# A change to a kernel

A Trainium2 kernel in raw Bass. Each change is traced through the code before it is run; then its result is given, and at the end why.

## The inputs

From the reference program:

~~~python
kernel_name = 'mk_macaron_d4_jaxref_r8_6fdff7'
~~~

The reference program's inputs, by name, type and shape:

~~~text
L0_attn_inputs: float32 [16, 256, 128]
L0_attn_key_param_tokens: float32 [512, 128]
L0_attn_value_param_tokens: float32 [512, 128]
L0_ffn_router_w: float32 [8, 128]
L0_ffn_w1: float32 [8, 256, 128]
L0_ffn_b1: float32 [8, 256]
L0_ffn_w2: float32 [8, 128, 256]
L0_ffn_b2: float32 [8, 128]
L1_attn_Wq: float32 [128, 128]
L1_attn_bq: float32 [128]
L1_attn_Wk: float32 [128, 128]
L1_attn_bk: float32 [128]
L1_attn_Wv: float32 [128, 128]
L1_attn_bv: float32 [128]
L1_attn_Wo: float32 [128, 128]
L1_attn_bo: float32 [128]
L1_ffn_Wr: float32 [128, 2]
L1_ffn_br: float32 [2]
L1_ffn_Wg: float32 [128, 8]
L1_ffn_bg: float32 [8]
L1_ffn_W1: float32 [8, 128, 512]
L1_ffn_b1: float32 [8, 512]
L1_ffn_W2: float32 [8, 512, 128]
L1_ffn_b2: float32 [8, 128]
L1_ffn_D1: float32 [128, 512]
L1_ffn_d1b: float32 [512]
L1_ffn_D2: float32 [512, 128]
L1_ffn_d2b: float32 [128]
L2_attn_Wq: float32 [128, 128]
L2_attn_Wk: float32 [128, 128]
L2_attn_Wv: float32 [128, 128]
L2_attn_Wo: float32 [128, 128]
L2_ffn_router_weight: float32 [16, 128]
L2_ffn_router_bias: float32 [16]
L2_ffn_w_gate: float32 [16, 64, 128]
L2_ffn_w_up: float32 [16, 64, 128]
L2_ffn_w_down: float32 [16, 128, 64]
L3_attn_Wq: float32 [128, 128]
L3_attn_Wk: float32 [128, 128]
L3_attn_Wv: float32 [128, 128]
L3_ffn_W1: float32 [512, 128]
L3_ffn_b1: float32 [512]
L3_ffn_W2: float32 [128, 512]
L3_ffn_b2: float32 [128]
~~~

## The kernel

This version passes the check below. Parts that the changes do not touch are left out, as marked.

~~~python
from contextlib import ExitStack
import numpy as np
import concourse.bass as bass
from concourse import mybir
F32 = mybir.dt.float32
F32R = mybir.dt.float32r
U32 = mybir.dt.uint32
BF16 = mybir.dt.bfloat16
ALU = mybir.AluOpType
ACT = mybir.ActivationFunctionType
AX = mybir.AxisListType
P = 128
D = 128
B, T = 16, 256
TOK = B * T
CH = 512
NT = CH // P
NC = TOK // CH
# ... lines 19 to 29 left out
GLU = dict(kind="glu", name="glu", n=8, ne=8, act=ACT.Silu, route="grouped", coef=0.5)
# ... lines 31 to 34 left out
def columns(parts):
    at, out = 0, {}
    for name, width in parts:
        out[name] = (at, width)
        at += width
    return out, at
# ... lines 41 to 43 left out
WB_COLS, WB_N = columns([("w1", 36 * D), ("w2", 36 * D)])
WA_COLS, WA_N = columns([("gate", 8 * D), ("up", 8 * D), ("down", 8 * D), ("router2", D), ("sel2", 8 * D),
                         ("wq2", D), ("wk2", D), ("wv2", D), ("wo2", D),
                         ("wq3", D), ("wk3", D), ("wv3", D), ("pad", D)])
W3_N = 8 * D
B_PIECE = WB_N // (3 * NC)
A_PIECE = WA_N // NC
assert B_PIECE * 3 * NC == WB_N and A_PIECE * NC == WA_N
C_COLS, C_N = columns([("ident", P), ("iota", 16), ("bias2", 16), ("b1_0", 16), ("b2_0", 8),
# ... lines 53 to 66 stand in the diff
        def sb(name, shape, dt=F32):
            return ctx.enter_context(nc.sbuf_tensor(name, shape, dt))
        def sem(name):
            return ctx.enter_context(nc.semaphore(name))
        x = sb("x", [P, TOK])
        z_hi, z_lo = sb("z_hi", [P, 2, CH], F32R), sb("z_lo", [P, 2, CH], F32R)
# ... lines 73 to 89 left out
        h_hi, h_lo = sb("h_hi", [P, 3, CH], F32R), sb("h_lo", [P, 3, CH], F32R)
        gain = sb("gain", [P, 2, CH])
        scaled = sb("scaled", [P, 2, CH])
        yT = sb("yT", [P, CH])
        z_tok = sb("z_tok", [P, NT, D])
        stats = sb("stats", [P, NT, 6])
# ... lines 96 to 110 left out
        cs = sb("cs", [P, NT, 32])
# ... lines 112 to 117 left out
        cT = sb("cT", [32, 2, CH], F32R)
# ... lines 119 to 132 left out
        bank = [ctx.enter_context(nc.psum_tensor(f"bank{i}", [P, CH], F32)) for i in range(8)]
        h_bank = [bank[0], bank[1], bank[4]]
        y_bank = [bank[2], bank[3]]
        gain_bank = bank[5]
# ... lines 137 to 147 left out
        z_done, zT_done, zhi_done, zlo_done = sem("z_done"), sem("zT_done"), sem("zhi_done"), sem("zlo_done")
        logits_done, lgT_done, back_done = sem("logits_done"), sem("lgT_done"), sem("back_done")
        route_step, exp_done, csT_done, cT_done = sem("route_step"), sem("exp_done"), sem("csT_done"), sem("cT_done")
        up_done, act_done = sem("up_done"), sem("act_done")
        hi_by_act, hi_by_dve, lo_done = sem("hi_by_act"), sem("hi_by_dve"), sem("lo_done")
        gain_mm, gain_done = sem("gain_mm"), sem("gain_done")
        y_done, scaled_done = sem("y_done"), sem("scaled_done")
        added = sem("added")
        yT_done, turned, x_done = sem("yT_done"), sem("turned"), sem("x_done")
# ... lines 157 to 163 left out
        glu_mm, silu_done, glu_uv, glu_h, glu_hi, glu_lo, glu_y = [sem(n) for n in (
# ... lines 165 to 171 left out
        def wait(eng, s, value):
            if isinstance(value, int) and value <= 0:
                return
            eng.wait_ge(s, value)
# ... lines 176 to 182 left out
        PAIRS = [before(L, lambda y: y["n"] if y["kind"] == "glu" else 0) for L in range(NL + 1)]
        GLUS = [before(L, lambda y: 1 if y["kind"] == "glu" else 0) for L in range(NL + 1)]
        PATS = [before(L, lambda y: 1 if y["kind"] == "pattention" else 0) for L in range(NL + 1)]
# ... lines 186 to 188 left out
        class Job:
            def __init__(self, L, c, u, pair=0):
                self.L, self.c, self.u, self.pair, self.y = L, c, u, pair, layers[L]
                self.J = L * NC + c
                self.R = ROUTED[L] + c
                n, ne = self.y["n"], self.y["ne"]
                self.tiles = TILES[L] + c * n
                self.half_tiles = TILES[L] // 2 + c * (n // 2)
                self.experts = EXPERTS[L] + c * ne
                self.gains = GAINS[L] + c * ne
                self.adds = ADDS[L] + c * (ne - 1)
                self.rsteps = RSTEPS[L] + c * R_STEPS.get(self.y["route"], 0)
        def job_first(job):
            return isinstance(job.c, int) and job.c == 0
# ... lines 203 to 211 stand in the diff
            return job.tiles
        def behind(job, prev, k, lag):
            if k >= lag:
                return job, k - lag
            if joined(job):
                return prev, prev.y["n"] + k - lag
            return None, 0
        def tail(job, after, lag):
            return 0 if after is not None and joined(after) else lag
        YT = [before(L, lambda y: 0 if y["kind"] == "ffn" and y["route"] else 1) for L in range(NL + 1)]
        def each_job(eng, main):
            for L in range(NL):
                def pair(c0, number):
                    for u in range(2):
                        c = c0 + u
                        job = Job(L, c, u, number)
                        if u == 1:
                            prev = Job(L, c0, 0)
                        elif isinstance(c0, int) and c0 == 0:
                            prev = Job(L - 1, NC - 1, 1) if L else None
                        else:
                            prev = Job(L, c0 - 1, 1)
                        if prev is not None and prev.y["kind"] == "retention":
                            prev = None
                        if isinstance(c, int) and c == NC - 1:
                            after = Job(L + 1, 0, 0) if L + 1 < NL else None
                        else:
                            after = Job(L, c + 1, 1 - u)
                        main(job, prev, after)
                pair(0, 0)
                with eng.Fori(1, NC // 2 - 1) as i:
                    pair(i * 2, i)
                pair(NC - 2, NC // 2 - 1)
        def hook_names(after):
            names = list(HOOKS) if after is not None else ["fin"]
            return names if after is None or after.y["route"] else names[:5]
# ... lines 248 to 251 left out
            return out
        def attention_hooks(job, after):
            groups = SEQ * job.y["heads"] // job.y["per"]
            names = hook_names(after)
            return spread(names[:5], groups), names[5:]
# ... lines 257 to 264 stand in the diff
            return out
        def weights(job, part, k):
            name = job.y["name"]
            if name == "ff0":
                a = W0_COLS[f"{part}_{k // 2}"][0] + (k % 2) * P
                return w0_hi[:, a:a + P], w0_lo[:, a:a + P]
            if name == "ff3":
                a = (0 if part == "w1" else 512) + k * P
                return w3_hi[:, a:a + P], w3_lo[:, a:a + P]
            if name == "ff1":
                a = WB_COLS[part][0] + k * P
                return wb_hi[:, a:a + P], wb_lo[:, a:a + P]
            raise ValueError(name)
# ... lines 278 to 296 left out
        def _(sp):
# ... lines 298 to 303 left out
            for i, (src, at, n) in enumerate(FIRST):
                if i >= 2:
                    sp.wait_ge(first_piece_split, i - 1)
                sp.dma_start(stage[:, i % 2, 0:n], {"ws": ws, "w0": w0}[src][:, at:at + n]).then_inc(first_piece_in[i % 2], 16)
# ... lines 308 to 329 left out
        def _(pool):
# ... lines 331 to 338 left out
            def rstd_of(job):
                pool.wait_ge(mean_done, job.J + 1)
                nc.gpsimd.tensor_tensor(var_eps[:, :], mean_var[:, :, 1], eps[:, :], ALU.add).then_inc(eps_added, 1)
                pool.wait_ge(eps_added, job.J + 1)
                wait(pool, z_done, job.J)
                nc.gpsimd.tensor_tensor(rstd[:, :], var_eps[:, :], minus_half[:, :], ALU.pow).then_inc(rstd_done, 1)
            def split_piece(number, slot, of_slot, hi, lo, n):
                w = stage[:, slot, 0:n]
                pool.wait_ge(piece_in[slot], of_slot * 16)
# ... lines 348 to 350 left out
            def weights_ahead(job):
                if job.L < 3 and NL > 3:
                    at = bass.ds(job.J * B_PIECE, B_PIECE)
                    split_piece(job.J, job.u, (job.L * NC // 2) + job.pair + 1, wb_hi[:, at], wb_lo[:, at], B_PIECE)
                if job.L == 5 and NL > 6:
                    at = bass.ds(job.c * A_PIECE, A_PIECE)
                    split_piece(job.c + 3 * NC, job.u, (3 * NC // 2) + job.pair + 1, wa_hi[:, at], wa_lo[:, at], A_PIECE)
            def add_expert(job, e):
# ... lines 359 to 369 stand in the diff
                    per = y["n"] // y["ne"]
                    hooks = hooks_at(job, after, TILE_AT)
                    for k in range(y["n"] + tail(job, after, 3)):
                        of, tile = behind(job, prev, k, 3)
                        if y["route"] and of is not None and tile % per == per - 1 and tile >= per:
                            add_expert(of, tile // per)
                        if k < y["n"] and "stats" in hooks[k]:
# ... lines 377 to 379 left out
                elif y["kind"] == "pattention":
                    pool.wait_ge(pa_squares, (PATS[job.L] + job.c) * NT + NT)
                    nc.gpsimd.tensor_tensor(norm[:, :], norm[:, :], per_key[:, :], ALU.mult).then_inc(pa_mean, 1)
                    pool.wait_ge(pa_mean, PATS[job.L] + job.c + 1)
                    nc.gpsimd.tensor_tensor(norm[:, :], norm[:, :], minus_half[:, :], ALU.pow).then_inc(pa_norm, 1)
                    if after is not None:
                        rstd_of(after)
                    weights_ahead(job)
                elif y["kind"] == "attention":
                    keys_of_heads(job, after)
                elif y["kind"] == "retention":
# ... lines 391 to 401 stand in the diff
            def keys_of_heads(job, after):
                y = job.y
                groups = SEQ * y["heads"] // y["per"]
                hooks, late_hooks = attention_hooks(job, after)
                G = GROUPS[job.L] + job.c * groups
# ... lines 407 to 409 left out
                for g in range(groups):
                    if y["heads"] > 1:
# ... lines 412 to 417 left out
                        nc.gpsimd.tensor_tensor(gain[:, g % 2, :].rearrange("p (h t) -> p h t", h=2), pool_k, hm,
                                                ALU.mult).then_inc(at_keys, 1)
# ... lines 420 to 424 left out
        def _(act):
            def hook(h, after):
                if h == "zsplit":
                    act.wait_ge(zT_done, after.J + 1)
                    nc.scalar.activation(z_hi[:, after.u, :], turn_bank[:, :], ACT.Copy).then_inc(zhi_done, 1)
                elif h == "logitsT":
                    act.wait_ge(logits_done, after.R + 1)
                    bias = {"ff0": "rb0", "ff1": "rb1", "glu": "rb2"}[after.y["name"]]
                    nc.scalar.activation(lgT[0:32, :], route_bank[0:32, :], ACT.Identity,
                                         bias=const(bias, 32)).then_inc(lgT_done, 1)
                elif h == "rx":
                    route = after.y["route"]
                    w = R_WIDTH[route]
                    act.wait_ge(route_step, after.rsteps + R_BEFORE_EXP[route])
                    src = lg if route == "grouped" else masked
                    nc.scalar.activation(ex[:, :, 0:w], src[:, :, 0:w],
                                         ACT.Sigmoid if route == "grouped" else ACT.Exp).then_inc(exp_done, 1)
                elif h == "cT":
                    act.wait_ge(csT_done, after.R + 1)
                    nc.scalar.activation(cT[:, after.u, :], route_bank[0:32, :], ACT.Copy).then_inc(cT_done, 1)
            def tile(job, k):
# ... lines 446 to 448 left out
                m = slot(job, k)
                bias = const({"ff0": "b1_0", "ff1": "b1_1", "ff3": "b1_3"}[y["name"]], P, k, k + 1)
                nc.scalar.activation(hidden[:, m, :], h_bank[m][:, :], y["act"], bias=bias).then_inc(act_done, 1)
                if k % 2 == 0:
                    act.wait_ge(act_done, job.tiles + k + 1)
# ... lines 454 to 461 stand in the diff
                    per = y["n"] // y["ne"]
                    hooks = hooks_at(job, after, TILE_AT)
                    for k in range(y["n"] + tail(job, after, 2)):
                        if k < y["n"]:
                            tile(job, k)
                        of, at = behind(job, prev, k, 2)
                        if y["route"] and of is not None and at % per == 0:
                            gain_of(of, at // per)
                        if k < y["n"]:
                            for h in hooks[k]:
                                hook(h, after)
                elif y["kind"] == "pattention":
                    n0 = PATS[job.L] + job.c
                    hooks = spread(hook_names(after), 6)
                    for h in hooks[0]:
                        hook(h, after)
                    for t in range(NT):
                        act.wait_ge(pa_logits, n0 * NT + t + 1)
                        if t == 0:
                            wait(act, pa_norm, n0)
                            wait(act, pa_turned, n0 * NT)
                            wait(act, pa_gelu, n0 * NT)
# ... lines 484 to 487 left out
                    act.wait_ge(pa_norm, n0 + 1)
                    for t in range(NT):
                        nc.scalar.activation(pat_rows(t), bank[t][:, :], ACT.Gelu, scale=norm[:, t:t + 1]).then_inc(pa_gelu, 1)
                    for k in range(4):
                        act.wait_ge(pa_turned, n0 * NT + k + 1)
                        nc.scalar.activation(h_hi[:, k % 3, :], bank[4 + k % 2][:, :], ACT.Copy).then_inc(pa_hi, 1)
# ... lines 494 to 502 left out
                elif y["kind"] == "retention":
                    if job_first(job):
                        act.wait_ge(yT_done, YT[job.L])
                    act.wait_ge(rt_proj, job.c * 3 + 1)
                    wait(act, rt_kv, job.c)
                    nc.scalar.activation(gain[:, 0, :], bank[0][:, :], ACT.Copy).then_inc(rt_keys, 1)
                    act.wait_ge(rt_proj, job.c * 3 + 2)
                    nc.scalar.activation(h_hi[:, 0, :], bank[1][:, :], ACT.Copy).then_inc(rt_vhi, 1)
                    act.wait_ge(rt_proj, job.c * 3 + 3)
                    nc.scalar.activation(queries[:, bass.ds(job.c * CH, CH)], bank[2][:, :], ACT.Copy).then_inc(rt_queries, 1)
                    for h in hook_names(after):
                        hook(h, after)
                elif y["kind"] == "glu":
                    n0 = PAIRS[job.L] + job.c * y["n"]
# ... lines 517 to 536 stand in the diff
            def attention(job, after):
                y = job.y
                heads, per = y["heads"], y["per"]
                groups = SEQ * heads // per
                A = ATTS[job.L] + job.c
                G = GROUPS[job.L] + job.c * groups
                hooks, late_hooks = attention_hooks(job, after)
# ... lines 544 to 546 left out
                for i, name in enumerate(("bq", "bk")):
# ... lines 548 to 550 left out
                    if heads > 1:
                        nc.scalar.activation(scaled[:, i, :], bank[i][:, :], ACT.Identity, bias=const(name)).then_inc(at_qk, 1)
                    else:
                        nc.scalar.activation(scaled[:, i, :], bank[i][:, :], ACT.Copy).then_inc(at_qk, 1)
                def turned_out(g):
                    act.wait_ge(at_turned, G + g + 1)
                    wait(act, at_pv, G + g - 1)
                    nc.scalar.activation(turned_p[:, g % 2, 0:2 * per * P], bank[4][:, 0:2 * per * P], ACT.Copy).then_inc(at_out_a, 1)
                for g in range(groups):
# ... lines 560 to 565 left out
                    for qb in range(2):
                        for h in range(per):
                            keys = (qb + 1) * P
                            at = h * P if qb == 0 else per * P + h * 2 * P
# ... lines 570 to 580 left out
                wait(act, turned, job.J)
                nc.scalar.activation(yT[:, :], bank[7][:, :], ACT.Copy).then_inc(at_raw, 1)
                act.wait_ge(at_back, A + 1)
                nc.scalar.activation(h_hi[:, 0, :], bank[5][:, :], ACT.Copy).then_inc(at_hi, 1)
# ... lines 585 to 592 left out
        def _(dve):
            routing = []
            def hook(h, prev, after):
                if h == "fin" and prev is not None:
                    dve.wait_ge(turned, prev.J + 1)
                    at = bass.ds(prev.c * CH, CH)
                    nc.vector.scalar_tensor_tensor(out=x[:, at], in0=turn_bank[:, :], scalar=prev.y["coef"],
                                                   in1=x[:, at], op0=ALU.mult, op1=ALU.add).then_inc(x_done, 1)
                elif h == "stats":
                    if after.L:
                        wait(dve, x_done, after.J - NC + 1)
                    elif isinstance(after.c, int) and after.c == 0:
                        dve.wait_ge(first_in, 16)
                    else:
                        dve.wait_ge(rest_in, 16)
                    wait(dve, mean_done, after.J)
                    for t in range(NT):
                        ins = nc.vector.bn_stats(stats[:, t, :], x[:, bass.ds(after.c * CH + t * D, D)])
                    ins.then_inc(stats_done, 1)
                    dve.wait_ge(stats_done, after.J + 1)
                    wait(dve, z_done, after.J)
                    carry_wait()
                    for t in range(NT):
                        ins = nc.vector.bn_aggr(mean_var[:, t, :], stats[:, t, :])
                    ins.then_inc(mean_done, 1)
                elif h == "z":
                    dve.wait_ge(rstd_done, after.J + 1)
                    wait(dve, zT_done, after.J)
                    for t in range(NT):
                        ins = nc.vector.tensor_scalar(z_tok[:, t, :], x[:, bass.ds(after.c * CH + t * D, D)],
                                                      mean_var[:, t, 0:1], rstd[:, t:t + 1], ALU.subtract, ALU.mult)
                    ins.then_inc(z_done, 1)
                elif h == "zsplit":
                    dve.wait_ge(zhi_done, after.J + 1)
                    nc.vector.tensor_tensor(z_lo[:, after.u, :], turn_bank[:, :], z_hi[:, after.u, :].bitcast(F32),
                                            ALU.subtract).then_inc(zlo_done, 1)
                elif h == "r1":
                    route_first(after)
                elif h == "r2a":
                    routing.append(route_second(after))
                    next(routing[-1])
                elif h in ("r2b", "r2c"):
                    next(routing[-1])
                elif h == "r2d":
                    assert next(routing[-1], None) is None
# ... lines 638 to 676 left out
            def route_second(job):
# ... lines 678 to 732 left out
                wait(dve, csT_done, job.R)
                nc.vector.tensor_copy(cs[:, :, 0:16], cs_r[:, :, :].bitcast(F32))
                step(nc.vector.tensor_tensor(cs[:, :, 16:32], cw[:, :, :], cs_r[:, :, :].bitcast(F32), ALU.subtract))
                assert count[0] == R_STEPS[kind], (kind, count[0])
            def tile(job, k):
                m = slot(job, k)
                if k % 2 == 0:
                    dve.wait_ge(hi_by_act, job.half_tiles + k // 2 + 1)
                else:
                    dve.wait_ge(act_done, job.tiles + k + 1)
                    nc.vector.tensor_copy(h_hi[:, m, :], hidden[:, m, :]).then_inc(hi_by_dve, 1)
                    dve.wait_ge(hi_by_dve, job.half_tiles + k // 2 + 1)
                nc.vector.tensor_tensor(h_lo[:, m, :], hidden[:, m, :], h_hi[:, m, :].bitcast(F32),
                                        ALU.subtract).then_inc(lo_done, 1)
            def scale_expert(job, e):
                y = job.y
                dve.wait_ge(y_done, job.experts + e + 1)
# ... lines 750 to 764 stand in the diff
                    per = y["n"] // y["ne"]
                    hooks = hooks_at(job, after, TILE_AT)
                    for k in range(y["n"] + tail(job, after, 3)):
                        if k < y["n"]:
                            tile(job, k)
                        of, at = behind(job, prev, k, 3)
                        if of is not None and at % per == per - 1:
                            scale_expert(of, at // per)
                        if k < y["n"]:
                            for h in hooks[k]:
                                hook(h, prev, after)
                elif y["kind"] == "pattention":
                    n0 = PATS[job.L] + job.c
                    hooks = spread(hook_names(after), 6)
# ... lines 779 to 781 left out
                    for k in range(4):
                        dve.wait_ge(pa_hi, n0 * NT + k + 1)
                        nc.vector.tensor_tensor(h_lo[:, k % 3, :], bank[4 + k % 2][:, :], h_hi[:, k % 3, :].bitcast(F32),
                                                ALU.subtract).then_inc(pa_lo, 1)
                        for h in hooks[2 + k]:
                            hook(h, prev, after)
                    dve.wait_ge(pa_y, n0 + 1)
                    wait(dve, turned, job.J)
                    nc.vector.tensor_copy(yT[:, :], bank[0][:, :]).then_inc(yT_done, 1)
                elif y["kind"] == "attention":
# ... lines 792 to 794 left out
                elif y["kind"] == "retention":
                    retention(job, prev, after)
                elif y["kind"] == "glu":
                    n0 = PAIRS[job.L] + job.c * y["n"]
                    hooks = hooks_at(job, after)
                    for k in range(y["n"]):
# ... lines 801 to 816 stand in the diff
                                        ALU.subtract).then_inc(glu_lo, 1)
            def ternary_weights():
                count = [0]
                def step(ins):
                    count[0] += 1
# ... lines 822 to 824 left out
                step(nc.vector.tensor_scalar(w_size[:, 2:4], bank[7][:, 0:2], 1.0 / (4 * D * D), 1e-8, ALU.mult, ALU.max))
                nc.vector.tensor_scalar(w_size[:, 4:6], w_size[:, 2:4], 0.5, None, ALU.mult)
                step(nc.vector.tensor_scalar(w_size[:, 6:8], w_size[:, 2:4], -0.5, None, ALU.mult))
                for m in range(2):
# ... lines 829 to 831 left out
                    at = slice(512 * m, 512 * (m + 1))
# ... lines 833 to 840 left out
            def retention(job, prev, after):
# ... lines 842 to 846 left out
                nc.vector.tensor_tensor(h_lo[:, 0, :], bank[1][:, :], h_hi[:, 0, :].bitcast(F32), ALU.subtract).then_inc(rt_vlo, 1)
# ... lines 848 to 850 left out
                nc.vector.tensor_tensor(scaled[:, 0, :], bank[3][:, :], gain[:, 0, :], ALU.mult).then_inc(rt_kv, 1)
                dve.wait_ge(rt_kv, c + 1)
                for b in range(SEQ):
                    nc.vector.tensor_tensor(moments[:, 0, :], moments[:, 0, :], scaled[:, 0, b * T:(b + 1) * T],
                                            ALU.add).then_inc(rt_moment, 1)
# ... lines 856 to 860 left out
            def retention_end(job):
                nc.vector.tensor_tensor_scan(states[:, 1:T], decay[:, 1:T], moments[:, 0, 1:T], 0.0,
                                             ALU.mult, ALU.add).then_inc(rt_scan, 1)
# ... lines 864 to 869 left out
                with dve.Fori(0, NC) as c:
                    J = job.L * NC + c
                    at = bass.ds(c * CH, CH)
                    dve.wait_ge(turned, J)
                    nc.vector.tensor_tensor(yT[:, :].rearrange("p (b t) -> p b t", b=SEQ),
                                            queries[:, at].rearrange("p (b t) -> p b t", b=SEQ),
                                            states_t[:, :].rearrange("p (o t) -> p o t", o=1).broadcast_to([P, SEQ, T]),
                                            ALU.mult).then_inc(yT_done, 1)
                    dve.wait_ge(turned, J + 1)
                    nc.vector.tensor_tensor(x[:, at], turn_bank[:, :], x[:, at], ALU.add).then_inc(x_done, 1)
            def attention(job, prev, after):
# ... lines 881 to 885 left out
                hooks, late_hooks = attention_hooks(job, after)
                scale = float(D // heads) ** -0.5
                values, turned_p = attention_buffers(job)
# ... lines 889 to 953 left out
            for i, (src, at, n) in enumerate(FIRST):
                hi, lo = {"ws": (ws_hi, ws_lo), "w0": (w0_hi, w0_lo)}[src]
                dve.wait_ge(first_piece_in[i % 2], 16 * (i // 2 + 1))
                nc.vector.tensor_copy(hi[:, at:at + n], stage[:, i % 2, 0:n]).then_inc(first_piece_hi, 1)
# ... lines 958 to 964 left out
            last = Job(NL - 1, NC - 1, 1)
            hook("fin", last, None)
        @block.tensor
        def _(pe):
            def product(out, w, z, start, stop):
                (w_hi, w_lo), (a_hi, a_lo) = w, z
                nc.tensor.matmul(out, w_hi, a_hi, start=start, stop=False)
                nc.tensor.matmul(out, w_hi, a_lo, start=False, stop=False)
                return nc.tensor.matmul(out, w_lo, a_hi, start=False, stop=stop)
            def hook(h, prev, after):
                if h == "fin" and prev is not None:
                    if prev.y["kind"] == "ffn" and prev.y["route"]:
                        pe.wait_ge(added, prev.adds + prev.y["ne"] - 1)
                    else:
                        pe.wait_ge(yT_done, YT[prev.L] + prev.c + 1)
                    pe.wait_ge(zlo_done, prev.J + (3 if after is not None else 1 if job_is_last(prev) else 2))
                    for t in range(NT):
                        ins = nc.tensor.transpose(turn_bank[:, t * P:(t + 1) * P], yT[:, t * P:(t + 1) * P], ident)
                    ins.then_inc(turned, 1)
                elif h == "zT":
                    pe.wait_ge(z_done, after.J + 1)
                    if after.y["kind"] == "retention" and not job_first(after):
                        pe.wait_ge(x_done, after.L * NC - (isinstance(after.c, int) and after.c == 1))
                    else:
                        wait(pe, x_done, after.J - 2)
                    for t in range(NT):
                        ins = nc.tensor.transpose(turn_bank[:, t * P:(t + 1) * P], z_tok[:, t, :], ident)
                    ins.then_inc(zT_done, 1)
                elif h == "logits":
                    pe.wait_ge(zlo_done, after.J + 1)
                    wait(pe, cT_done, after.R)
                    product(route_bank[:, :], router(after), z_of(after), True, True).then_inc(logits_done, 1)
                elif h == "back":
                    pe.wait_ge(const_ready, 1)
                    pe.wait_ge(lgT_done, after.R + 1)
                    for t in range(NT):
                        ins = nc.tensor.transpose(route_bank[:, t * P:(t + 1) * P], lgT[:, t * P:(t + 1) * P], ident)
                    ins.then_inc(back_done, 1)
                elif h == "cs":
                    pe.wait_ge(route_step, after.rsteps + R_STEPS[after.y["route"]])
                    for t in range(NT):
                        ins = nc.tensor.transpose(route_bank[0:32, t * P:(t + 1) * P], cs[:, t, :], ident)
                    ins.then_inc(csT_done, 1)
            def z_of(job):
                return z_hi[:, job.u, :], z_lo[:, job.u, :]
            def up(job, k):
                first_piece(job, k)
                wait(pe, act_done, tile_before(job, k))
                product(h_bank[slot(job, k)][:, :], weights(job, "w1", k), z_of(job), True, True).then_inc(up_done, 1)
# ... lines 1014 to 1016 left out
            def gain_bc(job, e):
                wait(pe, gain_done, job.gains + e)
                nc.tensor.matmul(gain_bank[:, :], sel1[:, e, :], cT[:, job.u, :], start=True, stop=True).then_inc(gain_mm, 1)
            def down(job, k):
                per = job.y["n"] // job.y["ne"]
                e = k // per
# ... lines 1023 to 1032 stand in the diff
            def main(job, prev, after):
                y = job.y
                pe.wait_ge(zlo_done, job.J + 1)
                if y["kind"] == "ffn":
                    per = y["n"] // y["ne"]
                    hooks = hooks_at(job, after, PE_AT)
                    if y["route"]:
                        pe.wait_ge(cT_done, job.R + 1)
                    if job.L and layers[job.L - 1]["kind"] != "ffn":
                        quiet(job)
                    if y["name"] == "ff3" and job_first(job):
                        pe.wait_ge(ternary_step, TERNARY_STEPS)
                    if not joined(job):
                        for k in range(3):
                            up(job, k)
                    for k in range(y["n"]):
# ... lines 1049 to 1053 left out
                        elif after is not None and joined(after):
                            if k == y["n"] - 3:
                                pe.wait_ge(zlo_done, after.J + 1)
# ... lines 1057 to 1063 left out
                elif y["kind"] == "attention":
                    if y["heads"] == 1 and isinstance(job.c, int) and job.c == 0:
                        pe.wait_ge(ternary_sum, 2)
                        wait(pe, cT_done, ROUTED[job.L])
# ... lines 1068 to 1073 left out
            def retention(job, prev, after):
# ... lines 1075 to 1078 left out
                product(bank[0][:, :], late("wk3"), z_of(job), True, True).then_inc(rt_proj, 1)
                product(bank[1][:, :], late("wv3"), z_of(job), True, True).then_inc(rt_proj, 1)
                product(bank[2][:, :], late("wq3"), z_of(job), True, True).then_inc(rt_proj, 1)
                pe.wait_ge(rt_vlo, c + 1)
                nc.tensor.matmul(bank[3][:, :], ones_r[:, :], h_hi[:, 0, :], start=True, stop=False)
                nc.tensor.matmul(bank[3][:, :], ones_r[:, :], h_lo[:, 0, :], start=False, stop=True).then_inc(rt_vsum, 1)
                if isinstance(c, int) and c == NC - 1:
# ... lines 1086 to 1089 left out
                    pe.wait_ge(zlo_done, job.J + 1)
                    with pe.Fori(0, NC) as i:
                        pe.wait_ge(yT_done, i + (YT[job.L] + 1))
# ... lines 1093 to 1095 left out
                        ins.then_inc(turned, 1)
                for h in hook_names(after):
                    hook(h, prev, after)
            def quiet(job):
                if isinstance(job.c, int) and job.c == 0:
                    before_ = layers[job.L - 1]
                    if before_["kind"] == "ffn" and before_["route"]:
                        pe.wait_ge(scaled_done, GAINS[job.L])
                        pe.wait_ge(added, ADDS[job.L])
                    else:
                        wait(pe, yT_done, YT[job.L])
            def z_tile(job, t):
                return z_hi[:, job.u, t * P:(t + 1) * P], z_lo[:, job.u, t * P:(t + 1) * P]
            def pattention(job, prev, after):
                n0 = PATS[job.L] + job.c
                hooks = spread(hook_names(after), 6)
# ... lines 1112 to 1114 left out
                wait(pe, yT_done, YT[job.L] + job.c)
                for t in range(NT):
                    product(bank[t][:, :], z_tile(job, t), small("key"), True, True).then_inc(pa_logits, 1)
# ... lines 1118 to 1120 left out
                for k in range(4):
                    pe.wait_ge(pa_gelu, n0 * NT + NT)
                    if k >= 2:
                        pe.wait_ge(pa_lo, n0 * NT + k - 1)
                    elif k < 2:
                        wait(pe, pa_lo, n0 * NT)
# ... lines 1127 to 1129 left out
                    if k >= 1:
                        pat_down(n0, k - 1)
                    for h in hooks[2 + k]:
                        hook(h, prev, after)
                pat_down(n0, 3)
            def pat_down(n0, k):
                pe.wait_ge(pa_lo, n0 * NT + k + 1)
                ins = product(bank[0][:, :], small("value", k * P, (k + 1) * P), (h_hi[:, k % 3, :], h_lo[:, k % 3, :]), k == 0, k == 3)
                if k == 3:
                    ins.then_inc(pa_y, 1)
            def glu(job, prev, after):
                n = job.y["n"]
                n0 = PAIRS[job.L] + job.c * n
# ... lines 1143 to 1171 stand in the diff
                groups = SEQ * heads // per
                A = ATTS[job.L] + job.c
                G = GROUPS[job.L] + job.c * groups
                hooks, late_hooks = attention_hooks(job, after)
                values, turned_p = attention_buffers(job)
                quiet(job)
                wait(pe, yT_done, YT[job.L] + job.c)
                w = small if heads > 1 else late
                n = "1" if heads > 1 else "2"
                product(bank[0][:, :], w("wq" + n), z_of(job), True, True).then_inc(at_proj, 1)
                product(bank[1][:, :], w("wk" + n), z_of(job), True, True).then_inc(at_proj, 1)
                for t in range(NT):
                    ins = product(bank[2][:, t * P:(t + 1) * P], z_tile(job, t), w("wv" + n), True, True)
# ... lines 1185 to 1206 left out
                def turn(g):
                    pe.wait_ge(at_probs, G + g + 1)
                    wait(pe, at_out_a, G + g)
                    wait(pe, at_out_d, G + g)
                    probs = hidden[:, :, :].rearrange("p a n -> p (a n)").rearrange("p (s n) -> p s n", s=2)[:, g % 2, :]
                    for h in range(per):
                        nc.tensor.transpose(bank[4][:, 2 * h * P:(2 * h + 1) * P], probs[:, h * P:(h + 1) * P], ident)
                        at = per * P + h * 2 * P
                        nc.tensor.transpose(bank[4][:, (2 * h + 1) * P:(2 * h + 2) * P], probs[:, at:at + P], ident)
                        ins = nc.tensor.transpose(bank[5][:, h * P:(h + 1) * P], probs[:, at + P:at + 2 * P], ident)
                    ins.then_inc(at_turned, 1)
                def weigh(g):
                    b, hp = g // (groups // SEQ), g % (groups // SEQ)
                    pe.wait_ge(at_out_a, G + g + 1)
                    pe.wait_ge(at_out_d, G + g + 1)
                    for h in range(per):
                        at = (hp * per + h) * D
                        head = hp * per + h
                        nc.tensor.matmul(bank[7][:, b * T:(b + 1) * T], values[:, 2 * b, at:at + D],
                                         turned_p[:, g % 2, 2 * h * P:(2 * h + 2) * P],
                                         start=head == 0, stop=False, skip_group_check=True)
                        ins = nc.tensor.matmul(bank[7][:, b * T + P:(b + 1) * T], values[:, 2 * b + 1, at:at + D],
                                               turned_p[:, g % 2, (2 * per + h) * P:(2 * per + h + 1) * P],
                                               start=False, stop=head == heads - 1, skip_group_check=True)
                    ins.then_inc(at_pv, 1)
                pe.wait_ge(at_v, A + 1)
                wait(pe, cT_done, job_routed(job))
# ... lines 1234 to 1276 left out
def lay_out(i):
# ... lines 1278 to 1280 left out
    w1, w2 = i["L0_ffn_w1"], i["L0_ffn_w2"]
# ... lines 1282 to 1329 left out
~~~

## The check

Each version is built for the chip and then run in the instruction-level simulator with its race detector on. The run must end, and the outputs must be finite and agree with the reference within bounds. A version can fail by a data race, a semaphore race, a deadlock, NaN or inf, wrong values, a read of memory that it has not written, or a refusal by the build. The simulator fills memory that was never written with NaN and refuses most reads of bytes that still belong to an earlier tile.

## Change 1, to the kernel above

~~~diff
--- before.py
+++ after.py
@@ -53,14 +53,17 @@
                        ("b1_1", 36), ("b2_1", 9), ("b1_3", 4), ("b2_3", 1), ("rb0", 1), ("rb1", 1), ("rb2", 1),
                        ("bq", 1), ("bk", 1), ("bo", 1), ("bv", D), ("hmask", HEADS), ("cmask", P)])
 HOOKS = ["stats", "z", "zT", "zsplit", "fin", "logits", "logitsT", "back", "r1", "rx", "r2a", "r2b", "r2c", "r2d", "cs", "cT"]
-PE_AT = {"zT": 1, "logits": 3, "fin": 4, "back": 5, "cs": 12}
-TILE_AT = {"stats": 0, "z": 1, "zsplit": 4, "logitsT": 6, "fin": 7, "r1": 8, "rx": 9,
-           "r2a": 10, "r2b": 11, "r2c": 12, "r2d": 13, "cT": 15}
+PE_AT = {"zT": 2, "logits": 4, "fin": 5, "back": 6, "cs": 13}
+TILE_AT = {"stats": 0, "z": 2, "zsplit": 5, "logitsT": 7, "fin": 8, "r1": 9, "rx": 10,
+           "r2a": 11, "r2b": 12, "r2c": 13, "r2d": 14, "cT": 15}
 R_STEPS = {"softmax": 13, "softmax_dense": 14, "grouped": 23}
 TERNARY_STEPS = 14
 R_BEFORE_EXP = {"softmax": 3, "softmax_dense": 3, "grouped": 1}
 R_WIDTH = {"softmax": 8, "softmax_dense": 10, "grouped": 16}
 FIRST = [("ws", 0, 256)] + [("w0", i * 512, 512) for i in range(8)] + [("ws", 256 + i * 512, 512) for i in range(3)]
+GLU_AT = {"stats": 0, "z": 1, "zT": 1, "zsplit": 2, "logits": 2, "fin": 3, "logitsT": 3, "back": 3, "r1": 4, "rx": 4,
+          "r2a": 4, "r2b": 5, "r2c": 5, "r2d": 6, "cs": 6, "cT": 6}
+assert all(k < GLU["n"] - 1 for k in GLU_AT.values())
 def twelve_sublayers(nc, x_in, w0, ws, wb, wa, w3, cst, sel, x_out, layers=LAYERS):
     NL = len(layers)
     with ExitStack() as ctx:
@@ -203,9 +206,11 @@
         def job_is_last(job):
             return job.L == NL - 1 and isinstance(job.c, int) and job.c == NC - 1
         def joined(job):
-            return job.y["kind"] == "ffn" and bool(job.y["route"]) and not job_first(job)
+            return bool(job.y["route"]) and not job_first(job)
         def slot(job, k):
             return (k + (job.u if job.y["n"] % 3 else 0)) % 3
+        def turn(job, e):
+            return (e + (job.u if job.y["ne"] % 2 else 0)) % 2
         def tile_before(job, k):
             if k >= 3 or joined(job) and (job.y["n"] % 3 == 0 or job.u == 1):
                 return job.tiles + k - 2
@@ -257,8 +262,12 @@
         def hooks_at(job, after, places=None):
             names = hook_names(after)
             n = job.y["n"]
-            if job.y["route"] and job.y["kind"] == "ffn":
-                return [[h for h in names if places.get(h) == k] for k in range(n)]
+            if job.y["kind"] == "glu":
+                return [[h for h in names if GLU_AT[h] == k] for k in range(n)]
+            if job.y["route"]:
+                last = {"cs": n - 3, "cT": n - 1}
+                at = {h: max(places[h], min(last[h], places[h] + 3)) if h in last else places[h] for h in places}
+                return [[h for h in names if at.get(h) == k] for k in range(n)]
             out = [[] for _ in range(n)]
             for i, h in enumerate(names):
                 out[min(n - 1, 1 + i * (n - 1) // len(names))].append(h)
@@ -359,11 +368,11 @@
                 pool.wait_ge(scaled_done, job.gains + e + 1)
                 if e == 1:
                     wait(pool, turned, job.J)
-                    a = scaled[:, 0, :]
+                    a = scaled[:, turn(job, 0), :]
                 else:
                     pool.wait_ge(added, job.adds + e - 1)
                     a = yT[:, :]
-                nc.gpsimd.tensor_tensor(yT[:, :], a, scaled[:, e % 2, :], ALU.add).then_inc(added, 1)
+                nc.gpsimd.tensor_tensor(yT[:, :], a, scaled[:, turn(job, e), :], ALU.add).then_inc(added, 1)
             def main(job, prev, after):
                 y = job.y
                 if y["kind"] == "ffn":
@@ -391,11 +400,12 @@
                     if after is not None:
                         rstd_of(after)
                 elif y["kind"] == "glu":
+                    n0 = PAIRS[job.L] + job.c * y["n"]
                     hooks = hooks_at(job, after)
                     for k in range(y["n"]):
-                        pool.wait_ge(glu_uv, PAIRS[job.L] + job.c * y["n"] + k + 1)
+                        pool.wait_ge(glu_uv, n0 + k + 1)
                         pool.wait_ge(gain_done, job.gains + k + 1)
-                        wait(pool, glu_lo, PAIRS[job.L] + job.c * y["n"] + (k - 2 if k >= 3 else 0))
+                        wait(pool, glu_lo, n0 + (k - 2 if k >= 3 else (-1, 0, -2)[k]))
                         nc.gpsimd.tensor_tensor(hidden[:, k % 3, :], scaled[:, k % 2, :], gain[:, k % 2, :], ALU.mult).then_inc(glu_h, 1)
                         if k >= 1 and "stats" in hooks[k - 1]:
                             rstd_of(after)
@@ -454,8 +464,8 @@
                     nc.scalar.activation(h_hi[:, m, :], hidden[:, m, :], ACT.Copy).then_inc(hi_by_act, 1)
             def gain_of(job, e):
                 act.wait_ge(gain_mm, job.gains + e + 1)
-                wait(act, scaled_done, job.gains + (e - 1 if e >= 2 else 0))
-                nc.scalar.activation(gain[:, e % 2, :], gain_bank[:, :], ACT.Copy).then_inc(gain_done, 1)
+                wait(act, scaled_done, job.gains + e - 1)
+                nc.scalar.activation(gain[:, turn(job, e), :], gain_bank[:, :], ACT.Copy).then_inc(gain_done, 1)
             def main(job, prev, after):
                 y = job.y
                 if y["kind"] == "ffn":
@@ -517,20 +527,18 @@
                     hooks = hooks_at(job, after)
                     for k in range(y["n"]):
                         act.wait_ge(glu_mm, n0 + k + 1)
-                        if k < 2:
-                            wait(act, glu_h, n0)
-                        else:
-                            act.wait_ge(glu_h, n0 + k - 1)
+                        wait(act, glu_h, n0 + k - 1)
                         nc.scalar.activation(scaled[:, k % 2, :], glu_bank(0, k)[:, :], ACT.Silu).then_inc(silu_done, 1)
+                        if k == 0 and joined(job):
+                            glu_split(n0 - y["n"], y["n"] - 1)
                         act.wait_ge(gain_mm, job.gains + k + 1)
                         nc.scalar.activation(gain[:, k % 2, :], gain_bank[:, :], ACT.Copy).then_inc(gain_done, 1)
                         if k >= 1:
                             glu_split(n0, k - 1)
                             for h in hooks[k - 1]:
                                 hook(h, after)
-                    glu_split(n0, y["n"] - 1)
-                    for h in hooks[-1]:
-                        hook(h, after)
+                    if tail(job, after, 1):
+                        glu_split(n0, y["n"] - 1)
             def glu_split(n0, k):
                 act.wait_ge(glu_h, n0 + k + 1)
                 nc.scalar.activation(h_hi[:, k % 3, :], hidden[:, k % 3, :], ACT.Copy).then_inc(glu_hi, 1)
@@ -750,15 +758,13 @@
                 b2 = const({"ff0": "b2_0", "ff1": "b2_1", "ff3": "b2_3"}[y["name"]], P, e, e + 1)
                 if y["route"]:
                     dve.wait_ge(gain_done, job.gains + e + 1)
-                    if e >= 2:
-                        wait(dve, added, job.adds + e - 2 + (e == 2))
-                    else:
-                        wait(dve, added, job.adds)
-                    nc.vector.scalar_tensor_tensor(out=scaled[:, e % 2, :], in0=y_bank[e % 2][:, :], scalar=b2,
-                                                   in1=gain[:, e % 2, :], op0=ALU.add, op1=ALU.mult).then_inc(scaled_done, 1)
+                    wait(dve, added, job.adds + (e - 1 if e < 2 else max(e - 2, 1)))
+                    m = turn(job, e)
+                    nc.vector.scalar_tensor_tensor(out=scaled[:, m, :], in0=y_bank[m][:, :], scalar=b2,
+                                                   in1=gain[:, m, :], op0=ALU.add, op1=ALU.mult).then_inc(scaled_done, 1)
                 else:
                     wait(dve, turned, job.J)
-                    nc.vector.tensor_scalar(yT[:, :], y_bank[e % 2][:, :], b2, None, ALU.add).then_inc(yT_done, 1)
+                    nc.vector.tensor_scalar(yT[:, :], y_bank[turn(job, e)][:, :], b2, None, ALU.add).then_inc(yT_done, 1)
             def main(job, prev, after):
                 y = job.y
                 if y["kind"] == "ffn":
@@ -801,16 +807,21 @@
                         dve.wait_ge(silu_done, n0 + k + 1)
                         nc.vector.tensor_tensor(scaled[:, k % 2, :], scaled[:, k % 2, :], glu_bank(1, k)[:, :],
                                                 ALU.mult).then_inc(glu_uv, 1)
+                        if k == 0 and joined(job):
+                            glu_split(n0 - y["n"], y["n"] - 1)
+                        if k == 1 and joined(job):
+                            glu_out(prev)
                         if k >= 1:
                             glu_split(n0, k - 1)
                             for h in hooks[k - 1]:
                                 hook(h, prev, after)
-                    glu_split(n0, y["n"] - 1)
-                    for h in hooks[-1]:
-                        hook(h, prev, after)
-                    dve.wait_ge(glu_y, GLUS[job.L] + job.c + 1)
-                    wait(dve, turned, job.J)
-                    nc.vector.tensor_copy(yT[:, :], bank[4][:, :]).then_inc(yT_done, 1)
+                    if tail(job, after, 1):
+                        glu_split(n0, y["n"] - 1)
+                        glu_out(job)
+            def glu_out(job):
+                dve.wait_ge(glu_y, GLUS[job.L] + job.c + 1)
+                wait(dve, turned, job.J)
+                nc.vector.tensor_copy(yT[:, :], bank[4][:, :]).then_inc(yT_done, 1)
             def glu_split(n0, k):
                 dve.wait_ge(glu_hi, n0 + k + 1)
                 nc.vector.tensor_tensor(h_lo[:, k % 3, :], hidden[:, k % 3, :], h_hi[:, k % 3, :].bitcast(F32),
@@ -1023,10 +1034,10 @@
                 pe.wait_ge(lo_done, job.tiles + k + 1)
                 if k % per == 0:
                     if job.y["route"]:
-                        wait(pe, scaled_done, job.gains + (e - 1 if e >= 2 else 0))
+                        wait(pe, scaled_done, job.gains + e - 1)
                     else:
                         wait(pe, yT_done, YT[job.L] + job.c)
-                ins = product(y_bank[e % 2][:, :], weights(job, "w2", k), (h_hi[:, slot(job, k), :], h_lo[:, slot(job, k), :]),
+                ins = product(y_bank[turn(job, e)][:, :], weights(job, "w2", k), (h_hi[:, slot(job, k), :], h_lo[:, slot(job, k), :]),
                               k % per == 0, k % per == per - 1)
                 if k % per == per - 1:
                     ins.then_inc(y_done, 1)
@@ -1143,29 +1154,39 @@
                 hooks = hooks_at(job, after)
                 quiet(job)
                 pe.wait_ge(cT_done, job.R + 1)
-                def pair(k):
-                    if k >= 2:
-                        pe.wait_ge(glu_uv, n0 + k - 1)
-                    else:
-                        wait(pe, glu_uv, n0)
+                def pair(job, k):
+                    wait(pe, glu_uv, PAIRS[job.L] + job.c * n + k - 1)
                     product(glu_bank(0, k)[:, :], late("gate", k * P, (k + 1) * P), z_of(job), True, True)
                     product(glu_bank(1, k)[:, :], late("up", k * P, (k + 1) * P), z_of(job), True, True).then_inc(glu_mm, 1)
+                def weigh(job, k):
                     wait(pe, gain_done, job.gains + k)
                     sel = late("sel2", k * P, (k + 1) * P)[0]
                     nc.tensor.matmul(gain_bank[:, :], sel[0:32, :], cT[:, job.u, :], start=True, stop=True).then_inc(gain_mm, 1)
-                pair(0)
-                pair(1)
+                if not joined(job):
+                    pair(job, 0)
+                    weigh(job, 0)
+                    pair(job, 1)
+                weigh(job, 1)
                 for k in range(n):
+                    if k + 2 < n:
+                        pair(job, k + 2)
+                        weigh(job, k + 2)
                     pe.wait_ge(glu_lo, n0 + k + 1)
                     if k == 0:
                         wait(pe, yT_done, YT[job.L] + job.c)
                     ins = product(bank[4][:, :], late("down", k * P, (k + 1) * P), (h_hi[:, k % 3, :], h_lo[:, k % 3, :]), k == 0, k == n - 1)
                     if k == n - 1:
                         ins.then_inc(glu_y, 1)
-                    if k + 2 < n:
-                        pair(k + 2)
                     for h in hooks[k]:
                         hook(h, prev, after)
+                    if k + 2 >= n and after is not None and joined(after):
+                        if k + 2 == n:
+                            pe.wait_ge(zlo_done, after.J + 1)
+                            pair(after, 0)
+                        else:
+                            pe.wait_ge(cT_done, after.R + 1)
+                            weigh(after, 0)
+                            pair(after, 1)
             def attention(job, prev, after):
                 y = job.y
                 heads, per = y["heads"], y["per"]
~~~

### Trace

1. Hunks in order.
- `PE_AT`/`TILE_AT` move most hooks one tile later; `GLU_AT` is new.
- `joined` now covers glu jobs. `turn(job, e)` picks the slot of `scaled`, `gain` and `y_bank`.
- `hooks_at` gets a glu branch and a shift for `cs`/`cT`.
- Pool: `add_expert` slots, and glu waits on `glu_lo`.
- ACT: `gain_of` waits `scaled_done`; glu waits `glu_h`; the last `glu_split` is deferred to the next job.
- DVE: `scale_expert` waits `added`; `glu_out` is deferred.
- PE: `down` uses `turn`. Glu splits `pair` from `weigh`, puts pair k+2 ahead of down k, and starts the next job's pairs 0 and 1 early.

2. Names. Inside PE `attention`, `def turn(g)` shadows the new helper, but only in that function; `down` sees the outer one. `weigh` is local to `glu` and to `attention`. `GLU_AT` holds all 16 names of `HOOKS`, its largest value is 6, and the assertion 6 < 7 holds. With `after` None, the only name is `fin`, at 3.

3. Slots of routed experts. With ne=8, prev ends with e=6 in slot 0 and e=7 in slot 1, so the next e=0 takes slot 0. With ne=9 (`b2_1` has width 9) and u=0, e=7 is in 1 and e=8 in 0; the next job has u=1, so e=0 takes slot 1. For u=1 into u=0, e=7 is in 0, e=8 in 1, and e=0 takes 0. Every expert therefore reuses the slot of two experts earlier, across jobs too. `scaled_done >= gains+e-1` covers exactly that expert, for both `gain` and `y_bank`.

4. Is `scaled` overwritten before Pool adds it? The waits are `adds + (e - 1 if e < 2 else max(e - 2, 1))`. For e=0, adds-1 means that all of prev's adds but the last are done, and the last reads the other slot. For e=1, adds+0 covers the last. For e=2 and e=3, adds+1 covers the first add, which reads both slots. For e=4, adds+2 covers add 2. All are exact. For ff3 (ne=1), bank `turn(job,0)`=u is used by both PE and DVE.

5. Ffn hook order, n=16. PE k=2 `zT` needs DVE's `z` at k=2, after `stats` at k=0 and Pool's rstd at k=0. The DVE tiles there need ups issued before. PE k=4 `logits` needs zsplit at ACT/DVE k=5; up(5) went out around PE k=2. PE k=5 `fin` needs prev's last add, at Pool k=2. PE k=6 `back` needs `logitsT` at ACT k=7.

PE `cs`: max(13, min(13,16))=13; it needs DVE `r2d` at k=14, whose tile 14 needs up(14) from PE k=11. ACT `cT` is at 15. The scale at DVE k=14 is e=5, needing down(11). With n=36, `cs` is at 16 and `cT` at 18, both later than `r2d` at 14. The exact place of `up` in the PE loop is partly left out; if the next job's up(0) precedes `cs` at k=13, its wait reaches at most ACT tile 15, which comes before the `cT` hook. No cycle appears.

6. Glu PE waits. `pair(k)` waits `glu_uv >= n0+k-1`. For k=0 that is prev's pair 6 consumed; n=8 is even, so parity carries over. For k=2 it is pair 0. The mapping of `glu_bank` is left out, but the distance of two is what the old waits had for k>=2. A DVE product follows `silu_done`, so ACT's read of the gate bank is covered as well. `weigh(k)` waits `gain_done >= gains+k`, which frees bank 5.

7. Do the joined jobs deadlock? At k=6 PE waits `glu_lo n0+7` (DVE k=7, split 6), then `cs` needs r2d, in `hooks[6]` and run at DVE k=7. Next come `zlo_done after.J+1`, satisfied by k=3 on DVE, and `pair(after,0)` with `glu_uv n0+7`, already met.

At k=7 PE waits `glu_lo n0+8`. The split of pair 7 now lies in the next job: ACT k=0 needs `glu_mm n0'+1`, which is pair(after,0), already issued; it runs silu, then split 7 needs `glu_h n0'`, from Pool k=7. DVE k=0 then gives `glu_lo n0+8`. PE runs down(7), waits `cT_done` (ACT hook at k=7), and issues weigh 0 and pair 1. ACT waits for `gain_mm` only after its deferred split. The chain closes.

8. Next job's start on PE: weigh(1) needs `gain_done +1` (ACT k=0). At k=0 pair(2) needs `glu_uv n0+1` (DVE k=0), and weigh(2) needs ACT k=1. Then come `glu_lo n0+1` and `yT_done YT+c`. DVE k=1 runs `glu_out(prev)` before split 0; `glu_y` is already due from down(7), and `turned >= prev.J` from prev's own `fin`. Bank 4 is thus read before down(0) restarts it.

9. Middle trip: PE k=1 `zT` needs DVE k=2; k=2 `logits` needs DVE k=3; k=3 `fin` needs `glu_out` from DVE k=1, and `back` needs ACT k=4. Each iteration k+1 on ACT/DVE needs pair(k+1) and weigh(k+1), issued at PE k-1. DVE k=5 does r1, ACT k=5 does rx, DVE k=5 continues with r2a: r1 comes earlier in name order, so rx's input exists.

10. Is `hidden` reused safely? Pool k=0 writes slot 0, last used by prev's pair 6: `n0-1` covers it. Pool k=1 writes slot 1, pair 7: `n0`. Pool k=2 writes slot 2, pair 5: `n0-2`. k=3 waits n0+1, which covers pair 0.

11. Is `h_hi` overwritten while PE reads? `glu_split` has no PE wait of its own. ACT split k runs after `glu_mm` for pair k+1, which is now issued before down(k-1) but after down(k-2). The needed one is down(k-3), and the Trainium skill's TensorE page states that matmuls complete in program order. At the seam, deferred split 7 needs down(4), and pair(after,0) follows down(6). Split 0 (slot 0) needs down(6), and pair(after,1) follows down(7). `h_lo` follows through `glu_hi`.

12. `scaled`/`gain` in glu: ACT k=0 waits `glu_h n0-1`, which is pair 6 in slot 0; k=1 waits n0, which is pair 7. `z_hi[u]` is rewritten only after `zT`, which PE issues after the older job's matmuls; `cT[u]` likewise after `csT_done`.

13. Edges. At c=0 `joined` is false, so pairs 0 and 1 are issued locally after `quiet`. At c=7 `after` is a first job, so `tail` gives 1 and split 7 and `glu_out` run at the end. In the Fori every job is joined and every next job too, so trips match. Negative integer waits are skipped by `wait`; symbolic ones start at c=2 and stay positive.

14. Weighing: no fault was found. The riskiest new access is ACT's deferred and subsequent writes of `h_hi` across jobs, closed by `act.wait_ge(glu_mm, n0 + k + 1)` with PE's order of completion. What remains is in the left-out lines, such as `glu_bank` and the PE ffn loop. The forecast is a pass.

Verdict before the run: it passes the check (chance of passing: 86 in 100).

### Result

The version passed the check.

## Why change 1 passed

A near version deadlocked:

~~~text
DeadlockException: Deadlock detected!
simulate(): machine quiescent with 15 timeline(s) still parked — deadlock:
  Core 0: PE waits for DVE, DVE waits for ACT, ACT waits for PE.
  The program has branches, so an instruction said to be still to come may never run.
  Core 0: PE is stuck at I-30491 (Matmult, kernel.py:982): glu_lo (Sem177) is 7 and must be >= 8. DVE I-16964 (TensorTensor, kernel.py:827) would add 1, but DVE is stuck at it; 88 more instructions would add to it.
[cut]
~~~

From that version to this one:

~~~diff
--- before.py
+++ after.py
@@ -530,9 +530,9 @@
                         wait(act, glu_h, n0 + k - 1)
                         nc.scalar.activation(scaled[:, k % 2, :], glu_bank(0, k)[:, :], ACT.Silu).then_inc(silu_done, 1)
+                        if k == 0 and joined(job):
+                            glu_split(n0 - y["n"], y["n"] - 1)
                         act.wait_ge(gain_mm, job.gains + k + 1)
                         nc.scalar.activation(gain[:, k % 2, :], gain_bank[:, :], ACT.Copy).then_inc(gain_done, 1)
-                        if k == 0 and joined(job):
-                            glu_split(n0 - y["n"], y["n"] - 1)
-                        elif k >= 1:
+                        if k >= 1:
                             glu_split(n0, k - 1)
                             for h in hooks[k - 1]:
~~~

The easiest place to break is the seam between two joined glu jobs. The last `glu_split` now runs in the next job, while PE still waits for its result.

At k=7 PE waits `glu_lo, n0 + 8` before down(7). Only after that does it issue `weigh(after, 0)`, which increments `gain_mm`. DVE's split 7 needs ACT's split 7. ACT places it directly after the next job's first `Silu`, under `if k == 0 and joined(job):`, and ahead of `act.wait_ge(gain_mm, job.gains + k + 1)`. That `Silu` needs only `glu_mm` from `pair(after, 0)`, which PE issued at k=6, and an earlier `glu_h`. So the split runs, `glu_lo` reaches 8, and PE goes on to the weigh.

The near version put the split below the `gain_mm` wait. Its message says "PE waits for DVE, DVE waits for ACT, ACT waits for PE", with PE at a Matmult where "`glu_lo` (Sem177) is 7 and must be >= 8". The 7 and 8 fit k=7 of the first glu job. The message does not print ACT's semaphore; from the moved lines it is `gain_mm`.

The deciding rule comes from the code: a wait must not stand ahead of work that the wait's own producer needs first.

The trace in hindsight. The forecast was right. Step 7 decided it: "ACT waits for `gain_mm` only after its deferred split" is the exact order that the near version reverses. Steps 8 to 11 close other seam risks: bank 4 is read by `glu_out(prev)` before down(0), `hidden` is covered by the offsets -1, 0 and -2, and `h_hi` by `glu_mm` with PE's completion order. Step 6 rests on the left-out mapping of `glu_bank`, and step 5 on the left-out part of PE's ffn loop. The pass settles both for the simulator only; no run on a chip is shown.

To carry over. When the last stage of one job is moved into the start of the next, list every wait ahead of it there, and check that each one's producer does not itself wait for that deferred stage.
